# A change to a kernel

A Trainium2 kernel in raw Bass. Each change is traced through the code before it is run; then its result is given, and at the end why.

## The kernel

This version passes the check below. Parts that the changes do not touch are left out, as marked.

~~~python
from contextlib import ExitStack
import numpy as np
import concourse.bass as bass
from concourse import mybir
F32 = mybir.dt.float32
F16 = mybir.dt.float16
U32 = mybir.dt.uint32
ALU = mybir.AluOpType
ACT = mybir.ActivationFunctionType
B, C, IMG, P = 64, 3, 224, 16
SIDE = IMG // P
NPATCH = SIDE * SIDE
HALF = NPATCH // 2
SEQ = NPATCH + 1
D = 192
DH = D // 2
KH, KW = P, P // 2 + 1
NFREQ = KH * KW
FCH = NFREQ // 2
NST = 64
E, HE, HS = 8, 192, 768
EPS = 1e-5
SCALE = 16.0
GI = 4
# ... lines 25 to 32 stand in the diff
CG = 8
NCG = D // CG
TC = NPATCH
# ... lines 36 to 42 stand in the diff
LAST_NT = 3
NBLK = NTOK // BT + 1
# ... lines 45 to 72 left out
def pixel_fold():
# ... lines 74 to 81 left out
    first = [p for p, _ in pairs] + selfs[:2]
    second = [q for _, q in pairs] + selfs[:2]
    return first, second, len(pairs), selfs[2:]
def dft_constants():
    first, _, npairs, rest = pixel_fold()
    kh, kw = np.meshgrid(np.arange(KH), np.arange(KW), indexing="ij")
    kh, kw = kh.reshape(-1), kw.reshape(-1)
    def col(p):
        return np.cos(2 * np.pi * ((kh * p[0] + kw * p[1]) % P) / P) / P
# ... lines 91 to 108 stand in the diff
def pieces_of(region, shapes):
    views, at = [], 0
# ... lines 111 to 119 left out
    assert at <= region.shape[1]
    return views
# ... lines 122 to 128 stand in the diff
    queue.dma_start(tile[HALF:HALF + 1].rearrange("p q c t -> p (q c) t"),
                    bass.AP(taps.tensor, n * (CG * RW) + SKIP, [(RW * D, 1), (RW, CG), (1, TC)])).then_inc(landed, 16)
def embed(nc, io, u, area, taps, resid, mixed, consts, early_in, row_out, yc, spare, weights):
    with ExitStack() as ctx:
        def sb(name, shape, dt=F32):
            return ctx.enter_context(nc.sbuf_tensor(name, shape, dt))
        def sem(name):
            return ctx.enter_context(nc.semaphore(name))
        free = [u[:, k, b:b + B // 4].rearrange("p b d -> p (b d)") for k in range(2) for b in (B // 2, 3 * B // 4)]
        ssm, v, p, q, t1, t2, t4, t8, t14, ta, tb = pieces_of(
# ... lines 139 to 141 left out
        sr, si = pieces_of(free[2], ((2, KA // 2, DH),) * 2)
        zpd, = pieces_of(free[3], ((2, DH, KA),))
# ... lines 144 to 153 stand in the diff
        hc = sb("hc", [3, D])
        cst = sb("cst", [3, 6])
        cmv = sb("cmv", [3, 2])
        cve = sb("cve", [3, 1])
# ... lines 158 to 344 stand in the diff
            for c in range(C):
                for k in range(2):
                    nc.tensor.matmul(psw[:, c // 2, (c % 2) * D:(c % 2 + 1) * D], fa[0:FCH, k, :], pws[0:FCH, k, c, :],
# ... lines 348 to 352 left out
            last.then_inc(s["wps_ready"], 1)
            def tap_products(g, m):
                half, n = divmod((g - KG) * GI + m, NCG // 2)
                part = slice(half * NST, (half + 1) * NST)
                ch = slice(n * CG, (n + 1) * CG)
                for k in range(2):
                    last = nc.tensor.matmul(psk[g % 2][:, m], zpd[part, k, ch].rearrange("n d a -> n (d a)"),
                                            zqd[part, k, ch].rearrange("n d b -> n (d b)"),
# ... lines 361 to 389 stand in the diff
        def _(dve):
            n = [0]
# ... lines 392 to 407 left out
            def twice(o, t):
                nc.vector.tensor_scalar(p[:, 0], t[:, 0], 2.0, None, ALU.add)
                step(nc.vector.tensor_copy(p[:, 1], t[:, 1]))
                cmul(o, t, p)
# ... lines 412 to 424 left out
            def coefficients():
# ... lines 426 to 437 left out
                tt(q[:, 2], q[:, 3], q[:, 2], ALU.subtract)
                nc.vector.tensor_tensor(zp[:, 0, 0], q[:, 0], v[:, 0], ALU.mult)
                tt(zp[:, 1, 0], q[:, 2], v[:, 0], ALU.mult)
# ... lines 441 to 474 stand in the diff
                    dve.sem_inc(s["powers_ready"], 1)
            def fold(g):
                for c in range(C):
                    n = C * g + c
# ... lines 479 to 501 stand in the diff
                for n in range(2 * GI):
# ... lines 503 to 513 stand in the diff
            step(nc.vector.tensor_scalar(v, v, 1.0 / 16, None, ALU.mult))
            order = 8
            step(nc.vector.tensor_scalar(p, v, 1.0 / order, None, ALU.mult))
            step(nc.vector.tensor_scalar(p[:, 0], p[:, 0], 1.0, None, ALU.add))
            dve.wait_ge(s["loaded_w"], 64)
            step(nc.vector.scalar_tensor_tensor(out=fw[0:FCH], in0=freq[0:FCH, 0], scalar=SCALE, in1=freq[0:FCH, 1],
                                                op0=ALU.mult, op1=ALU.mult))
# ... lines 521 to 553 stand in the diff
                                           op0=ALU.mult, op1=ALU.mult).then_inc(s["yc_ready"], 1)
def store_mixed(queue, y, mixed, n, done, first, last):
    for q in range(2):
        rows = mixed[2 * n + q].rearrange("(b l) d -> b (l d)", l=SEQ)[first:last, DQ:SEQ * DQ]
        queue.dma_start(rows, y[q * B + first:q * B + last].rearrange("p l d -> p (l d)")).then_inc(done, 16)
def mix(nc, u, area, y_stored, taps, mixed, early_in, row_out, spare, block_stored, io, weights):
    with ExitStack() as ctx:
        def sb(name, shape, dt=F32):
            return ctx.enter_context(nc.sbuf_tensor(name, shape, dt))
        def sem(name):
            return ctx.enter_context(nc.semaphore(name))
# ... lines 565 to 570 left out
        ps = ctx.enter_context(nc.psum_tensor("conv", [128, 4, 512], F32))
        t_in = [sem(f"t_in{i}") for i in range(NTAP)]
        conv0, conv1, y0, y1 = (sem(n) for n in ("conv0", "conv1", "y0", "y1"))
        block = ctx.enter_context(nc.Block())
# ... lines 575 to 577 left out
        def _(sp):
# ... lines 579 to 624 left out
        def _(act):
            for n in range(NCG):
                if n == HG:
                    act.wait_ge(y0, HG)
                    act.wait_ge(y1, HG)
                    store_mixed(act, y[0], mixed, 0, block_stored, 0, FIRST_IMAGES)
                act.wait_ge(conv0, n + 1)
                nc.scalar.mul(out_view(n, 0), sums(n, 0), 1.0 / SCALE).then_inc(y0, 1)
            act.wait_ge(y0, NCG)
            act.wait_ge(y1, NCG)
            store_mixed(act, y[1], mixed, 1, block_stored, 0, BLOCK_IMAGES)
            store_mixed(act, y[1], mixed, 1, y_stored, BLOCK_IMAGES, FIRST_IMAGES)
        @block.vector
        def _(dve):
            for n in range(NCG):
                dve.wait_ge(conv1, n + 1)
                nc.vector.tensor_scalar(out_view(n, 1), sums(n, 1), 1.0 / SCALE, None, ALU.mult).then_inc(y1, 1)
# ... lines 642 to 645 left out
    at, width = weight_pieces()[n]
    queue.dma_start(weights["stage"][n % 2][:, 0:width], io["w_all"][:, at:at + width]).then_inc(weights["in"][n % 2], 16)
def load_constants(nc, io, ctx):
    def sb(name, shape, dt=F32):
        return ctx.enter_context(nc.sbuf_tensor(name, shape, dt))
    k = {"w_r": sb("wrf", [128, 2, E + 1]),
         "ident": sb("ident", [128, 128], F16),
         "tri": sb("tri", [128, 128], F16),
         "iota": sb("iota", [128, NT, E]),
         "sgb": sb("sgb", [128, NT, E + 1]),
         "ids": sb("ids", [128, (NBLK + 1) * NT], U32),
         "ctab": sb("ctab", [128, table_fields()[1]]),
# ... lines 658 to 684 left out
    at = n - (0, OWN, OWN + SPARE)[part]
    return t["sums"][part][:, at:at + nt]
def shared_expert(nc, io, t, spare, area, block_stored, y_stored, weights, resid, mixed, routed, out, consts):
    with ExitStack() as ctx:
        def sb(name, shape, dt=F32):
            return ctx.enter_context(nc.sbuf_tensor(name, shape, dt))
        def sem(name):
            return ctx.enter_context(nc.semaphore(name))
        w, ident = t["w"], t["ident"]
# ... lines 694 to 696 left out
        wrf, tri, ids, ctab = (consts[n] for n in ("w_r", "tri", "ids", "ctab"))
        ones = sb("ones", [128, 128], F16)
        fields, _ = table_fields()
# ... lines 700 to 703 left out
        iota, sgb = consts["iota"], consts["sgb"]
        mhalf = sb("mhalf2", [128, NT, 1])
        eps = sb("eps2", [128, NT, 1])
# ... lines 707 to 717 left out
        mv = sb("mv2", [128, NT, 2])
        ve = sb("ve2", [128, NT, 1])
        rs = sb("rs2", [128, NT, 1])
        nm = sb("nm2", [128, NT, 1])
        nb = sb("nb2", [128, NT, 1])
# ... lines 723 to 774 left out
        block = ctx.enter_context(nc.Block())
# ... lines 776 to 836 left out
        def _(pe):
# ... lines 838 to 866 left out
            def up(c):
# ... lines 868 to 870 left out
                for k, (ps, done) in enumerate(((psg, "g_ps"), (psu, "u_ps"))):
# ... lines 872 to 876 left out
                    last.then_inc(s[done], 1)
            def down(c):
                b, m = divmod(c, NSH)
                pe.wait_ge(s["hl_ready"], c + 1)
                for t in range(NT):
# ... lines 882 to 886 left out
                    for a, (hx, k) in enumerate(prods):
                        last = nc.tensor.matmul(o, hx[m % 2][:, ts], wd[k][:, m],
# ... lines 889 to 895 stand in the diff
            router(0, NT)
# ... lines 897 to 912 left out
            for c in (NSH * NOW - 2, NSH * NOW - 1):
# ... lines 914 to 920 stand in the diff
            def normal(b, nt):
                act.wait_ge(s["nb_ready"], b + 1)
# ... lines 923 to 927 left out
            def x_high(b, nt):
# ... lines 929 to 932 left out
                nc.scalar.copy(xs[b % NR][:, 0:nt, 0:D], xn[:, 0:nt]).then_inc(s["xhi_ready"], 1)
            def x_out(b, nt):
# ... lines 935 to 942 left out
                nc.scalar.copy(xt[b % XR][:, 2, 0:nt * 128], px16[1][:, 0:nt * 128]).then_inc(s["xt_a"], 1)
            def tanh(b, nt):
                act.wait_ge(s["route"], ROUTE * b + 3)
                nc.scalar.activation(th[:, 0:nt], z[:, 0:nt], ACT.Tanh, scale=0.5).then_inc(s["th_ready"], 1)
            def silu(c):
# ... lines 948 to 950 left out
                nc.scalar.activation(sg[c % 2][:], psg[:, c % 2], ACT.Silu, scale=1.0 / SCALE).then_inc(s["sg_ready"], 1)
# ... lines 952 to 985 left out
        def _(pool):
# ... lines 987 to 991 left out
            def rstd(b, nt):
                pool.wait_ge(s["mv_ready"], b + 1)
                nc.gpsimd.tensor_tensor(ve[:, 0:nt], mv[:, 0:nt, 1:2], eps[:, 0:nt], ALU.add).then_inc(s["ve_ready"], 1)
                pool.wait_ge(s["ve_ready"], b + 1)
                if b:
                    pool.wait_ge(s["xn_ready"], b)
                nc.gpsimd.tensor_tensor(rs[:, 0:nt], ve[:, 0:nt], mhalf[:, 0:nt], ALU.pow).then_inc(s["rs_ready"], 1)
                pool.wait_ge(s["rs_ready"], b + 1)
                pool.wait_ge(s["nm_ready"], b + 1)
                nc.gpsimd.tensor_tensor(nb[:, 0:nt], nm[:, 0:nt], rs[:, 0:nt], ALU.mult).then_inc(s["nb_ready"], 1)
# ... lines 1002 to 1007 left out
            def send(b, t):
                q = b % NR
                if t == 0:
# ... lines 1011 to 1013 left out
                    nc.gpsimd.tensor_tensor(carry[:], eps[:, 0], eps[:, 0], ALU.add).then_inc(s["carried"], 1)
# ... lines 1015 to 1039 left out
                tiles_sent = sum(tiles(b) for b in range(q, NBLK, NR))
                pool.wait_ge(s[f"sent{q}"], 32 * tiles_sent)
# ... lines 1042 to 1048 stand in the diff
                dve.wait_ge(s[f"rows_in{q}"], 40 * (b - q) + 80)
                if b * NT >= OWN:
# ... lines 1051 to 1057 left out
                last.then_inc(s["stats_ready"], 1)
                dve.wait_ge(s["memsets"], 4)
                dve.wait_ge(s["stats_ready"], b + 1)
                if b:
                    dve.wait_ge(s["nb_ready"], b)
                for i in range(nt):
                    last = nc.vector.bn_aggr(mv[:, i], st[:, i])
                last.then_inc(s["mv_ready"], 1)
                dve.wait_ge(s["mv_ready"], b + 1)
                nc.vector.tensor_scalar(nm[:, 0:nt], mv[:, 0:nt, 0:1], -1.0, None, ALU.mult).then_inc(s["nm_ready"], 1)
# ... lines 1068 to 1070 left out
            def logits(b, q, nt):
                dve.wait_ge(s["lg_ps"], b + 1)
                src = psx[:, 1, 256:256 + 16 * nt].rearrange("p (t e) -> p t e", e=16)[:, :, 0:E + 1]
# ... lines 1074 to 1079 left out
                nc.vector.tensor_tensor(z[:, 0:nt, 0:1], m8[:, 0:nt, 0:1], m8[:, 0:nt, 1:2],
                                        ALU.subtract).then_inc(s["route"], 1)
# ... lines 1082 to 1177 left out
            def low(c):
                dve.wait_ge(s["hh_ready"], c + 1)
                nc.vector.tensor_tensor(hl[c % 2][:], hf[c % 2][:], hh[c % 2][:],
                                        ALU.subtract).then_inc(s["hl_ready"], 1)
# ... lines 1182 to 1237 left out
        def sb(name, shape, dt=F32):
            return ctx.enter_context(nc.sbuf_tensor("unit_" + name, shape, dt))
        w, ident = t["w"], t["ident"]
# ... lines 1241 to 1269 left out
        block = ctx.enter_context(nc.Block())
# ... lines 1271 to 1286 left out
        def _(sp):
            n = pairs(nc.sync)
            def load(i, q):
                wait(sp, "xt_ps", 2 * (i - 1))
                wait(sp, "words_ready", i - 1)
                at = table(nc.sync, 0, i)
                sp.dma_start(xu[q][:], routed[bass.ds(at, UNIT)].rearrange("(t p) d -> p t d", p=128)
                             ).then_inc(s[f"x_in{q}"], 16)
            schedule(n, sp, load)
            load(2 * n, 0)
# ... lines 1297 to 1465 left out
def finish(nc, t, weights, parts, out):
    with ExitStack() as ctx:
        def sb(name, shape, dt=F32):
            return ctx.enter_context(nc.sbuf_tensor("end_" + name, shape, dt))
# ... lines 1470 to 1486 left out
        block = ctx.enter_context(nc.Block())
# ... lines 1488 to 1496 left out
            def store(b):
                sp.wait_ge(all_added, b + 1)
                sums, lo = sums_of(t, b, tiles(b)), 0
                if b == NBLK - 1:
                    old = (NBLK - 1) * BT - LAST_START
                    sp.dma_start(out[LAST_START + old:LAST_START + 128], sums[old:128, 0]).then_inc(stored, 16)
                    lo, sums = 1, sums[:, 1:]
                    n[0] += 1
                rows = out[start(b) + lo * 128:start(b) + tiles(b) * 128].rearrange("(t p) d -> p t d", p=128)
                sp.dma_start(rows, sums).then_inc(stored, 16)
                n[0] += 1
# ... lines 1508 to 1550 left out
        def _(act):
            for c in range(CHUNKS + 1):
                if c < CHUNKS:
                    n = place(c)[2] * 128
                    act.wait_ge(g_ps, c + 1)
                    if c >= 2:
                        act.wait_ge(hf_ready, c - 1)
                    nc.scalar.activation(sg[c % 2][:, 0:n], psg[:, c % 2, 0:n], ACT.Silu,
                                         scale=1.0 / SCALE).then_inc(sg_ready, 1)
                if c >= 1:
                    n = place(c - 1)[2] * 128
                    act.wait_ge(hf_ready, c)
                    if c >= 3:
                        act.wait_ge(down_ps, c - 2)
                    nc.scalar.copy(hh[(c - 1) % 2][:, 0:n], hf[(c - 1) % 2][:, 0:n]).then_inc(hh_ready, 1)
        @block.gpsimd
        def _(pool):
            for b in range(NBLK):
                i, nt = b % RING, tiles(b)
                pool.wait_ge(y_in[i], 32 * (b // RING + 1))
                nc.gpsimd.tensor_tensor(y[i][:, 0, 0:nt], y[i][:, 0, 0:nt], y[i][:, 1, 0:nt],
                                        ALU.add).then_inc(pair_added, 1)
        @block.vector
        def _(dve):
# ... lines 1575 to 1582 left out
            def low(c):
                i, n = c % 2, place(c)[2] * 128
                dve.wait_ge(hh_ready, c + 1)
                nc.vector.tensor_tensor(hl[i][:, 0:n], hf[i][:, 0:n], hh[i][:, 0:n],
                                        ALU.subtract).then_inc(hl_ready, 1)
# ... lines 1588 to 1603 left out
            done = 0
# ... lines 1605 to 1617 left out
def build(nc, io, out):
    taps = nc.dram_tensor("taps", (D, RW), F32, kind="Internal").ap()
    resid = nc.dram_tensor("resid", (NTOK, D), F32, kind="Internal").ap()
    mixed = nc.dram_tensor("mixed", (4, NTOK, DQ), F32, kind="Internal").ap()
    routed = nc.dram_tensor("routed", (XROWS, RX // 2), U32, kind="Internal").ap()
    parts = nc.dram_tensor("parts", (2 * NTOK, D), F32, kind="Internal").ap()
    with ExitStack() as outer:
        y_stored = outer.enter_context(nc.semaphore("y_stored"))
        area = outer.enter_context(nc.sbuf_tensor("area", [128, AREA], F32))
        spare = outer.enter_context(nc.sbuf_tensor("spare", [128, NPATCH * DQ], F32))
        consts = load_constants(nc, io, outer)
        weights = {"stage": [outer.enter_context(nc.sbuf_tensor(f"stage{i}", [128, W_EXPERT], F32)) for i in range(2)],
                   "in": [outer.enter_context(nc.semaphore(f"stage_in{i}")) for i in range(2)]}
        block_stored = outer.enter_context(nc.semaphore("block_stored"))
        row_out = outer.enter_context(nc.semaphore("row_out"))
        early_in = [outer.enter_context(nc.semaphore(f"early_in{i}")) for i in range(NEARLY)]
        with ExitStack() as ctx:
            u = ctx.enter_context(nc.sbuf_tensor("u", [128, 2, B, D], F32))
            yc = ctx.enter_context(nc.sbuf_tensor("yc", [1, D], F32))
            embed(nc, io, u, area, taps, resid, mixed, consts, early_in, row_out, yc, spare, weights)
            mix(nc, u, area, y_stored, taps, mixed, early_in, row_out, spare, block_stored, io, weights)
# ... lines 1639 to 1648 stand in the diff
    return {"fa": fa, "fx": fx, "signs": signs, "iota": np.ascontiguousarray(iota),
            "ids": np.concatenate(ids, 1).astype(np.uint32), "ctab": table_constants(),
            "ident": np.eye(128, dtype=np.float16), "tri": np.triu(np.ones((128, 128)), 1).astype(np.float16)}
# ... lines 1652 to 1654 left out
    fields, at = {}, 0
# ... lines 1656 to 1670 left out
    for name, (at, width) in fields.items():
        t[:, at:at + width] = values[name]
    return t
def layout(inputs):
    g = {k.replace("L0_", ""): np.asarray(v) for k, v in inputs.items()}
    first, second, _, rest = pixel_fold()
    x = g["x"].reshape(B, C, SIDE, P, SIDE, P).transpose(1, 3, 5, 0, 2, 4).reshape(C, P * P, NG, GT)
    def pick(pix):
        return x[:, [r * P + s for r, s in pix]]
# ... lines 1680 to 1686 stand in the diff
    ww = np.tile(g["tok_freq_weight_w"], KH).reshape(2, FCH)
    a["freq"] = np.stack([wh, ww]).transpose(2, 0, 1)
    pos = g["tok_position_embeddings"][0]
    bias = np.broadcast_to(g["tok_proj_b"], (HALF, 2, D))
# ... lines 1691 to 1709 left out
    sgb = np.zeros((128, NT, E + 1), np.float32)
# ... lines 1711 to 1714 left out
def kernel(**inputs):
# ... lines 1716 to 1719 left out
    arrays, io = {}, {}
    for name, a in layout(inputs).items():
        arrays[f"in_{name}_dram"] = a
        io[name] = nc.dram_tensor(f"in_{name}_dram", a.shape, _mybir.dt.from_np(a.dtype), kind="ExternalInput").ap()
# ... lines 1724 to 1727 left out
~~~

## The check

Each version is built for the chip and then run in the instruction-level simulator with its race detector on. The run must end, and the outputs must be finite and agree with the reference within bounds. A version can fail by a data race, a semaphore race, a deadlock, NaN or inf, wrong values, a read of memory that it has not written, or a refusal by the build. The simulator fills memory that was never written with NaN and refuses most reads of bytes that still belong to an earlier tile.

## Change 1, to the kernel above

~~~diff
--- before.py
+++ after.py
@@ -25,8 +25,9 @@
 NG = B // GI
 GT = GI * NPATCH
 ROWS = 128
-NX = 18
-NSLOT = 6
+NX = 6
+NSLOT = 9
+NH = 3
 QG, RQ = 4, 32
 KA, KB = 15, 14
 KL = KA * KB
@@ -36,7 +37,7 @@
 DQ = DH // 2
 SKIP = KL - SEQ
 RW = SKIP + 1 + HALF + TC
-AREA = max(2 * NSLOT * GT, NPATCH * DQ)
+AREA = max(12 * GT, NPATCH * DQ)
 NEARLY = AREA // (CG * TC)
 NTOK = B * SEQ
 BT, NT = 512, 4
@@ -91,18 +92,18 @@
     fa = np.stack([col(p) * (1.0 if n < npairs else 0.5) for n, p in enumerate(first)], 1)
     fx = np.zeros((NFREQ, C, ROWS))
     for c in range(C):
-        for rep in range(3):
-            for k, p in enumerate(rest):
-                for j in range(QG):
-                    fx[:, c, RQ * j + rep * 6 + c * 2 + k] = col(p)
+        for k, p in enumerate(rest):
+            for j in range(QG):
+                fx[:, c, RQ * j + c * 2 + k] = col(p)
     fa = fa.reshape(2, FCH, ROWS).transpose(1, 0, 2)
     fx = fx.reshape(2, FCH, C, ROWS).transpose(1, 0, 2, 3)
     return np.ascontiguousarray(fa, np.float32), np.ascontiguousarray(fx, np.float32)
-def pixel_slots(area):
-    at = [area[:, n * GT:(n + 1) * GT] for n in range(2 * NSLOT)]
+def pixel_slots(area, spare):
+    held = AREA // GT
+    at = [area[:, n * GT:(n + 1) * GT] for n in range(held)]
+    at += [spare[:, n * GT:(n + 1) * GT] for n in range(2 * NSLOT - held)]
     return at[0::2], at[1::2]
-def load_pixels(sp, io, x_in, area, g, c):
-    xa, xb = pixel_slots(area)
+def load_pixels(sp, io, x_in, xa, xb, g, c):
     n = C * g + c
     for dst, src in ((xa, "xa"), (xb, "xb")):
         sp.dma_start(dst[n % NSLOT], io[src][g, :, c]).then_inc(x_in[n % NSLOT], 16)
@@ -122,7 +123,7 @@
 def toeplitz_slots(area):
     size = CG * TC
     return [area[0:HALF + 1, i * size:(i + 1) * size].rearrange("p (q c t) -> p q c t", q=2, c=CG // 2)
-            for i in range(NEARLY)]
+            for i in [*range(NEARLY // 2, NEARLY), *range(NEARLY // 2)]]
 def load_toeplitz(queue, taps, tile, n, landed):
     queue.dma_start(tile[0:HALF].rearrange("p q c t -> p (q c) t"),
                     bass.AP(taps.tensor, n * (CG * RW) + SKIP + 1, [(1, HALF), (RW, CG), (1, TC)])).then_inc(landed, 16)
@@ -144,10 +145,10 @@
         zp = zpd.rearrange("p k d a -> p k a d")[:, :, ::-1]
         fa, pw, pws, freq, fw = pieces_of(free[3], ((2, ROWS), (2, C, D), (2, C, D), (2, 2), (2,)))
         fx, = pieces_of(free[2], ((2, C, ROWS),))
-        w_hi = sb("w_hi", [ROWS, C + 1, D], F16)
-        w_lo = sb("w_lo", [ROWS, C, D], F16)
-        w_x = sb("w_x", [ROWS, D], F16)
-        signs = sb("signs", [ROWS, 2])
+        w32 = sb("w32", [ROWS, C + 1, D])
+        w_of = sb("w_of", [ROWS, QG, D])
+        ident = sb("ident32", [HALF, HALF])
+        signs = sb("signs", [ROWS, QG])
         kf = sb("kf", [CG * KA, NCG, CG * KB])
         zero = sb("zero", [DH, RW - KL])
         cl = sb("cl", [3, 2, D])
@@ -158,187 +159,174 @@
         crs = sb("crs", [3, 1])
         uc = sb("uc", [3, D])
         k0 = sb("k0", [1, D])
-        xa, xb = pixel_slots(area)
+        xa, xb = pixel_slots(area, spare)
         xe = [x[:, 0:GT] for x in weights["stage"]]
-        half = spare[:, 0:4 * C * GT // 2 + 4 * GT // 2].bitcast(F16)
-        xh = [half[:, i * C * GT:(i + 1) * C * GT].rearrange("p (c t) -> p c t", c=C) for i in range(2)]
-        xl = [half[:, i * C * GT:(i + 1) * C * GT].rearrange("p (c t) -> p c t", c=C) for i in (2, 3)]
-        eh = [half[:, (4 * C + i) * GT:(4 * C + i + 1) * GT] for i in range(2)]
-        es = [half[:, (4 * C + i) * GT:(4 * C + i + 1) * GT] for i in (2, 3)]
         add = sb("add", [HALF, 2, D])
         pos = sb("pos", [HALF, 2, D])
-        at = 4 * C * GT // 2 + 4 * GT // 2
+        at = 2 * NSLOT * GT - AREA
         size = GI * 2 * D
         h = [spare[0:HALF, at + i * size:at + (i + 1) * size].rearrange("p (m k d) -> p m k d", m=GI, k=2)
-             for i in range(2)]
+             for i in range(NH)]
         st = sb("st", [HALF, GI * 2, 6])
-        mv = [sb(f"mv{i}", [HALF, GI * 2, 2]) for i in range(2)]
+        mv = [sb(f"e_mv{i}", [HALF, GI * 2, 2]) for i in range(NH)]
         mhalf = sb("mhalf", [HALF, GI * 2, 1])
-        eps = sb("eps", [HALF, GI * 2, 1])
-        none = sb("none", [HALF, GI * 2, 1])
-        ve = sb("ve", [HALF, GI * 2, 1])
-        mr = sb("mr", [HALF, GI * 2, 1])
-        rs = [sb(f"rs{i}", [HALF, GI * 2, 1]) for i in range(2)]
-        nb = [sb(f"nb{i}", [HALF, GI * 2, 1]) for i in range(2)]
+        ve = [sb(f"e_ve{i}", [HALF, GI * 2, 1]) for i in range(NH)]
+        nm = [sb(f"e_nm{i}", [HALF, GI * 2, 1]) for i in range(NH)]
+        rs = [sb(f"e_rs{i}", [HALF, GI * 2, 1]) for i in range(NH)]
+        nb = [sb(f"e_nb{i}", [HALF, GI * 2, 1]) for i in range(NH)]
         ps = ctx.enter_context(nc.psum_tensor("ps", [128, 2 * GI, 512], F32))
         psw = ps[:, GI:GI + 2, 0:2 * D]
         psk = [ps[0:CG * KA, i * GI:(i + 1) * GI, 2 * D:2 * D + CG * KB] for i in range(2)]
-        names = ("loaded_w", "loaded_a", "loaded_c", "pos_in", "pws_ready", "wps_ready", "whi_ready", "w_ready",
+        names = ("loaded_w", "loaded_a", "loaded_c", "pos_in", "pws_ready", "wps_ready", "w_ready", "add_ready",
                  "cmv_ready", "cve_ready", "uc_ready", "vector_done", "powers_ready",
-                 "kf_ready", "zero_ready", "taps_out", "k0_in", "yc_ready", "out_done",
-                 "folded", "xh_ready", "xl_ready", "eh_ready", "es_ready", "tokens_ready",
-                 "h_ready", "stats_ready", "mv_ready", "ve_ready", "rs_ready", "mr_ready", "nb_ready", "const_ready",
-                 "u_ready", "h_out0", "h_out1")
+                 "kf_ready", "zero_ready", "taps_out", "taps_rest", "k0_in", "yc_ready", "out_done",
+                 "folded", "tokens_ready", "h_ready", "stats_ready", "mv_ready", "ve_ready", "rs_ready", "nb_ready",
+                 "const_ready", "u_ready", "h_out0", "h_out1", "h_out2")
         s = {name: sem(name) for name in names}
         x_in = [sem(f"x_in{i}") for i in range(NSLOT)]
         e_in = [sem(f"e_in{i}") for i in range(2)]
-        KG, NK = 5, NCG // GI
+        KG, NK = 8, NCG // GI
         block = ctx.enter_context(nc.Block())
         @block.sync
         def _(sp):
             def load_rest(m):
                 sp.dma_start(xe[m % 2][:], io["xe"][m]).then_inc(e_in[m % 2], 16)
-            def taps_rows():
+            def taps_rows(first, last, done):
+                sp.wait_ge(s["kf_ready"], -(-last // GI))
                 for i in range(CG):
-                    dst = bass.AP(taps.tensor, i * RW, [(KB, KA), (CG * RW, NCG), (1, KB)])
-                    sp.dma_start(dst, kf[i * KA:(i + 1) * KA, :, i * KB:(i + 1) * KB]).then_inc(s["taps_out"], 16)
+                    dst = bass.AP(taps.tensor, (first * CG + i) * RW, [(KB, KA), (CG * RW, last - first), (1, KB)])
+                    sp.dma_start(dst, kf[i * KA:(i + 1) * KA, first:last, i * KB:(i + 1) * KB]).then_inc(s[done], 16)
+            for dst, src in ((freq, "freq"), (pw, "pw"), (fa, "fa"), (fx, "fx")):
+                sp.dma_start(dst[0:FCH], io[src][:]).then_inc(s["loaded_w"], 16)
+            for n in range(C):
+                load_pixels(sp, io, x_in, xa, xb, 0, n)
+            load_rest(0)
+            for n in range(C, NSLOT):
+                load_pixels(sp, io, x_in, xa, xb, n // C, n % C)
+            load_rest(1)
+            sp.wait_ge(s["zero_ready"], 1)
+            for n in range(2):
+                sp.dma_start(taps[n * DH:(n + 1) * DH, KL:RW], zero[:]).then_inc(s["taps_out"], 16)
+            ready = -(-NEARLY // GI) * GI
+            for g in range(NG):
+                if g % QG == 0 and g >= 2 * QG:
+                    sp.wait_ge(s["tokens_ready"], GI * QG * (g // QG - 1))
+                    load_rest(g // QG)
+                if g == KG + NK:
+                    taps_rows(0, ready, "taps_out")
+                for c in range(C):
+                    n = C * g + c
+                    if n >= NSLOT:
+                        if c == 0:
+                            sp.wait_ge(s["tokens_ready"], GI * (g - NSLOT // C + 1))
+                        sp.wait_ge(s["folded"], n - NSLOT + 1)
+                        load_pixels(sp, io, x_in, xa, xb, g, c)
+            taps_rows(ready, NCG, "taps_rest")
+            sp.wait_ge(s["tokens_ready"], GI * (KG + NK))
+            sp.wait_ge(s["uc_ready"], 1)
+            sp.dma_start(u[HALF:HALF + 1, 0], uc[0:1].unsqueeze(1).to_broadcast([1, B, D])).then_inc(s["out_done"], 16)
+            sp.dma_start(resid.rearrange("(b l) d -> l b d", l=SEQ)[0:1],
+                         hc[0:1, :].unsqueeze(1).to_broadcast([1, B, D])).then_inc(s["out_done"], 16)
+            sp.wait_ge(s["taps_out"], 16 * (2 + CG))
+            for n, tile in enumerate(toeplitz_slots(area)):
+                if n == NEARLY // 2:
+                    sp.wait_ge(s["tokens_ready"], GI * NG)
+                load_toeplitz(sp, taps, tile, n, early_in[n])
+            sp.wait_ge(s["out_done"], 16 * 2)
+        @block.scalar
+        def _(act):
+            act.dma_start(ssm, io["ssm"][:]).then_inc(s["loaded_a"], 16)
+            act.dma_start(cl[:], io["cls"][:]).then_inc(s["loaded_c"], 16)
+            act.dma_start(signs[:], io["signs"][:]).then_inc(s["loaded_c"], 16)
+            act.dma_start(consts["ident"][:], io["ident"][:]).then_inc(s["loaded_c"], 16)
+            act.dma_start(add[:], io["pos"][0]).then_inc(s["pos_in"], 16)
+            act.dma_start(pos[:], io["pos"][1]).then_inc(s["pos_in"], 16)
             def taps_first():
                 with nc.allow_non_contiguous_dma(reason="one tap of each channel"):
                     for n in range(2):
                         for q in range(2):
                             rows = taps[n * DH:(n + 1) * DH, KL - 1].rearrange("(g q c) -> q g c", q=2, c=CG // 2)
                             dst = k0[:, n * DH + q * DQ:n * DH + (q + 1) * DQ]
-                            sp.dma_start(dst.rearrange("p (g c) -> p g c", c=CG // 2),
+                            act.dma_start(dst.rearrange("p (g c) -> p g c", c=CG // 2),
                                          rows[q:q + 1]).then_inc(s["k0_in"], 16)
-            for dst, src in ((freq, "freq"), (pw, "pw"), (fa, "fa"), (fx, "fx")):
-                sp.dma_start(dst[0:FCH], io[src][:]).then_inc(s["loaded_w"], 16)
-            for n in range(C):
-                load_pixels(sp, io, x_in, area, 0, n)
-            load_rest(0)
-            for n in range(C, NSLOT):
-                load_pixels(sp, io, x_in, area, n // C, n % C)
-            load_rest(1)
-            sp.wait_ge(s["zero_ready"], 1)
-            for n in range(2):
-                sp.dma_start(taps[n * DH:(n + 1) * DH, KL:RW], zero[:]).then_inc(s["taps_out"], 16)
-            for g in range(NG):
-                if g % QG == 0 and g >= 2 * QG:
-                    sp.wait_ge(s["es_ready"], g // QG - 1)
-                    load_rest(g // QG)
-                for c in range(C):
-                    n = C * g + c
-                    if n >= NSLOT:
-                        sp.wait_ge(s["xl_ready"], n - NSLOT + 1)
-                        load_pixels(sp, io, x_in, area, g, c)
-            sp.wait_ge(s["kf_ready"], NK)
-            taps_rows()
-            sp.wait_ge(s["uc_ready"], 1)
-            sp.dma_start(u[HALF:HALF + 1, 0], uc[0:1].unsqueeze(1).to_broadcast([1, B, D])).then_inc(s["out_done"], 16)
-            sp.dma_start(resid.rearrange("(b l) d -> l b d", l=SEQ)[0:1],
-                         hc[0:1, :].unsqueeze(1).to_broadcast([1, B, D])).then_inc(s["out_done"], 16)
-            sp.wait_ge(s["taps_out"], 16 * (2 + CG))
-            taps_first()
-            sp.wait_ge(s["xl_ready"], C * NG)
-            for n, tile in enumerate(toeplitz_slots(area)):
-                load_toeplitz(sp, taps, tile, n, early_in[n])
-            sp.wait_ge(s["yc_ready"], 1)
-            for c in range(4):
-                sp.dma_start(mixed[c].rearrange("(b l) d -> l b d", l=SEQ)[0:1],
-                             yc[0:1, c * DQ:(c + 1) * DQ].unsqueeze(1).to_broadcast([1, B, DQ])
-                             ).then_inc(row_out, 16)
-            sp.wait_ge(s["out_done"], 16 * 2)
-        @block.scalar
-        def _(act):
-            act.dma_start(ssm, io["ssm"][:]).then_inc(s["loaded_a"], 16)
-            act.dma_start(cl[:], io["cls"][:]).then_inc(s["loaded_c"], 16)
-            act.dma_start(signs[:], io["signs"][:]).then_inc(s["loaded_c"], 16)
-            act.dma_start(add[:], io["pos"][0]).then_inc(s["pos_in"], 16)
-            act.dma_start(pos[:], io["pos"][1]).then_inc(s["pos_in"], 16)
-            def split(g):
-                for c in range(C):
-                    n = C * g + c
-                    act.wait_ge(s["folded"], n + 1)
-                    if g >= 2 and c == 0:
-                        act.wait_ge(s["tokens_ready"], GI * (g - 1))
-                    nc.scalar.copy(xh[g % 2][:, c], xa[n % NSLOT][:]).then_inc(s["xh_ready"], 1)
-            def rest_high(m):
-                act.wait_ge(e_in[m % 2], 16 * (m // 2 + 1))
-                nc.scalar.copy(eh[m % 2][:], xe[m % 2][:]).then_inc(s["eh_ready"], 1)
+            def evict(g):
+                i = g % NH
+                if g >= NH:
+                    act.wait_ge(s[f"h_out{i}"], 32 * (g // NH))
+                    act.wait_ge(s["u_ready"], g - NH + 1)
+                    act.wait_ge(s["stats_ready"], g - NH + 1)
+                for m in range(GI):
+                    act.wait_ge(s["tokens_ready"], GI * g + m + 1)
+                    nc.scalar.mul(h[i][:, m].rearrange("p k d -> p (k d)"), ps[0:HALF, GI * (g % 2) + m, 0:2 * D],
+                                  1.0 / SCALE).then_inc(s["h_ready"], 1)
             def store(g):
                 act.wait_ge(s["h_ready"], GI * (g + 1))
                 rows = resid.rearrange("(b l) d -> b l d", l=SEQ)[GI * g:GI * (g + 1), 1:SEQ]
                 for k in range(2):
                     act.dma_start(rows[:, k * HALF:(k + 1) * HALF].rearrange("b l d -> l b d"),
-                                  h[g % 2][:, :, k]).then_inc(s[f"h_out{g % 2}"], 16)
+                                  h[g % NH][:, :, k]).then_inc(s[f"h_out{g % NH}"], 16)
             def normal(g):
                 act.wait_ge(s["nb_ready"], g + 1)
                 if g == NG // 2:
                     act.wait_ge(s["powers_ready"], 1)
                 if g == 3 * NG // 4:
                     act.wait_ge(s["tokens_ready"], GI * (KG + NK))
-                for n in range(2 * GI):
-                    last = nc.scalar.activation(u[0:HALF, n % 2, GI * g + n // 2], h[g % 2][:, n // 2, n % 2],
-                                                ACT.Identity, bias=nb[g % 2][:, n], scale=rs[g % 2][:, n])
+                for n in range(2 * GI if g < NG - 1 else GI):
+                    last = nc.scalar.activation(u[0:HALF, n % 2, GI * g + n // 2], h[g % NH][:, n // 2, n % 2],
+                                                ACT.Identity, bias=nb[g % NH][:, n], scale=rs[g % NH][:, n])
                 last.then_inc(s["u_ready"], 1)
             def taps_out_of(r):
-                act.wait_ge(s["h_ready"], GI * (KG + r + 1))
                 nc.scalar.copy(kf[:, r * GI:(r + 1) * GI], psk[(KG + r) % 2]).then_inc(s["kf_ready"], 1)
+            act.wait_ge(s["loaded_c"], 48)
+            nc.scalar.copy(ident[:], consts["ident"][0:HALF, 0:HALF])
             act.wait_ge(s["wps_ready"], 1)
-            nc.scalar.copy(w_hi[:].rearrange("p (i c) e -> p i (c e)", i=2), psw).then_inc(s["whi_ready"], 1)
+            nc.scalar.copy(w32[:].rearrange("p (i c) e -> p i (c e)", i=2), psw).then_inc(s["w_ready"], 1)
+            act.wait_ge(s["w_ready"], 1)
+            for j in range(QG):
+                last = nc.scalar.mul(w_of[:, j], w32[:, C], signs[:, j:j + 1])
+            last.then_inc(s["w_ready"], 1)
             for step in range(NG + 3):
-                if step < NG and step % QG == 0:
-                    rest_high(step // QG)
-                if step < NG:
-                    split(step)
-                if 0 <= step - 2 < NG:
-                    store(step - 2)
                 if 0 <= step - 3 < NG:
                     normal(step - 3)
-                if 0 <= step - 2 - KG < NK:
-                    taps_out_of(step - 2 - KG)
+                if 0 <= step - 1 < NG:
+                    evict(step - 1)
+                if 0 <= step - 1 - KG < NK:
+                    taps_out_of(step - 1 - KG)
+                if 0 <= step - 2 < NG - 1:
+                    store(step - 2)
+                if step == NG:
+                    store(NG - 1)
+                    act.wait_ge(s["taps_rest"], 16 * CG)
+                    taps_first()
                 if step >= NG:
-                    for name in (("w_r", "ident", "tri"), ("iota", "sgb"), ("ids", "ctab"))[step - NG]:
+                    for name in (("w_r", "tri"), ("iota", "sgb"), ("ids", "ctab"))[step - NG]:
                         act.dma_start(consts[name][:], io[name][:]).then_inc(consts["in"], 16)
-            for i in range(2):
-                act.wait_ge(s[f"h_out{i}"], 16 * NG)
+            act.wait_ge(s["yc_ready"], 1)
+            for c in range(4):
+                act.dma_start(mixed[c].rearrange("(b l) d -> l b d", l=SEQ)[0:1],
+                              yc[0:1, c * DQ:(c + 1) * DQ].unsqueeze(1).to_broadcast([1, B, DQ])
+                              ).then_inc(row_out, 16)
+            for i in range(NH):
+                act.wait_ge(s[f"h_out{i}"], 32 * len(range(i, NG, NH)))
         @block.gpsimd
         def _(pool):
-            def low(g):
-                for c in range(C):
-                    n = C * g + c
-                    pool.wait_ge(s["xh_ready"], n + 1)
-                    nc.gpsimd.tensor_tensor(xl[g % 2][:, c], xa[n % NSLOT][:], xh[g % 2][:, c],
-                                            ALU.subtract).then_inc(s["xl_ready"], 1)
             def rstd(g):
-                i = g % 2
-                pool.wait_ge(s["mv_ready"], g + 1)
-                if g >= 1:
-                    pool.wait_ge(s["rs_ready"], g)
-                nc.gpsimd.tensor_tensor(ve[:], mv[i][:, :, 1:2], eps[:], ALU.add).then_inc(s["ve_ready"], 1)
+                i = g % NH
                 pool.wait_ge(s["ve_ready"], g + 1)
-                if g >= 2:
-                    pool.wait_ge(s["u_ready"], g - 1)
-                nc.gpsimd.tensor_tensor(rs[i][:], ve[:], mhalf[:], ALU.pow).then_inc(s["rs_ready"], 1)
+                if g >= NH:
+                    pool.wait_ge(s["u_ready"], g - NH + 1)
+                nc.gpsimd.tensor_tensor(rs[i][:], ve[i][:], mhalf[:], ALU.pow).then_inc(s["rs_ready"], 1)
                 pool.wait_ge(s["rs_ready"], g + 1)
-                if g >= 1:
-                    pool.wait_ge(s["nb_ready"], g)
-                nc.gpsimd.tensor_tensor(mr[:], mv[i][:, :, 0:1], rs[i][:], ALU.mult).then_inc(s["mr_ready"], 1)
-                pool.wait_ge(s["mr_ready"], g + 1)
-                nc.gpsimd.tensor_tensor(nb[i][:], none[:], mr[:], ALU.subtract).then_inc(s["nb_ready"], 1)
+                nc.gpsimd.tensor_tensor(nb[i][:], nm[i][:], rs[i][:], ALU.mult).then_inc(s["nb_ready"], 1)
             nc.gpsimd.memset(zero[:], 0.0).then_inc(s["zero_ready"], 1)
             nc.gpsimd.memset(mhalf[:], -0.5).then_inc(s["const_ready"], 1)
-            nc.gpsimd.memset(eps[:], EPS).then_inc(s["const_ready"], 1)
-            nc.gpsimd.memset(none[:], 0.0).then_inc(s["const_ready"], 1)
-            pool.wait_ge(s["const_ready"], 3)
+            pool.wait_ge(s["const_ready"], 1)
             pool.wait_ge(s["cmv_ready"], 1)
             nc.gpsimd.tensor_scalar(cve[:], cmv[:, 1:2], EPS, None, ALU.add).then_inc(s["cve_ready"], 1)
             pool.wait_ge(s["cve_ready"], 1)
             nc.gpsimd.tensor_tensor(crs[:], cve[:], mhalf[0:3, 0], ALU.pow).then_inc(s["cve_ready"], 1)
-            for step in range(NG + 3):
-                if 0 <= step - 3 < NG:
-                    rstd(step - 3)
-                if step < NG:
-                    low(step)
+            for g in range(NG):
+                rstd(g)
         @block.tensor
         def _(pe):
             pe.wait_ge(s["pws_ready"], 1)
@@ -361,29 +349,32 @@
                                             start=(k == 0), stop=(k == 1))
                 return last
             for g in range(NG):
-                i, j = g % 2, g % QG
-                p = slice(RQ * j, RQ * j + NX)
+                i, j, e = g % 2, g % QG, g // QG
                 if g == 0:
-                    pe.wait_ge(s["w_ready"], 1)
-                pe.wait_ge(s["xl_ready"], C * g + C)
-                pe.wait_ge(s["es_ready"], g // QG + 1)
+                    pe.wait_ge(s["w_ready"], 2)
+                    pe.wait_ge(s["add_ready"], 1)
+                if j == 0:
+                    pe.wait_ge(e_in[e % 2], 16 * (e // 2 + 1))
+                pe.wait_ge(s["folded"], C * g + C)
                 for m in range(GI):
                     bank = GI * i + m
                     if g >= 2:
                         pe.wait_ge(s["h_ready"], GI * (g - 2) + m + 1)
                     if m == 0 and KG <= g - 2 < KG + NK:
                         pe.wait_ge(s["kf_ready"], g - 1 - KG)
-                    if m == 0 and g == KG:
-                        pe.wait_ge(s["powers_ready"], 1)
+                    nc.tensor.matmul(ps[0:HALF, bank, 0:2 * D], ident[:], add[:].rearrange("p k d -> p (k d)"),
+                                     start=True, stop=False, skip_group_check=True)
                     for k in range(2):
                         out = ps[0:HALF, bank, k * D:(k + 1) * D]
                         t = slice((2 * m + k) * HALF, (2 * m + k + 1) * HALF)
                         for c in range(C):
-                            nc.tensor.matmul(out, xh[i][:, c, t], w_hi[:, c], start=(c == 0), stop=False)
-                            nc.tensor.matmul(out, xh[i][:, c, t], w_lo[:, c], start=False, stop=False)
-                            nc.tensor.matmul(out, xl[i][:, c, t], w_hi[:, c], start=False, stop=False)
-                        last = nc.tensor.matmul(out, es[g // QG % 2][p, t], w_x[p], start=False, stop=True)
+                            nc.tensor.matmul(out, xa[(C * g + c) % NSLOT][:, t], w32[:, c], start=False, stop=False,
+                                             skip_group_check=True)
+                        last = nc.tensor.matmul(out, xe[e % 2][:, t], w_of[:, j], start=False, stop=True,
+                                                skip_group_check=True)
                     if KG <= g < KG + NK:
+                        if m == 0 and g == KG:
+                            pe.wait_ge(s["powers_ready"], 1)
                         last = tap_products(g, m)
                     last.then_inc(s["tokens_ready"], 1)
         @block.vector
@@ -441,34 +432,39 @@
             def chain(at):
                 if at == 0:
                     cmul(t1, v, p)
-                    for _ in range(4):
+                    for _ in range(2):
+                        twice(t1, t1)
+                if at == 1:
+                    for _ in range(2):
                         twice(t1, t1)
                     coefficients()
-                if at == 1:
+                if at == 2:
                     twice(t2, t1)
                     twice(t4, t2)
                     twice(t8, t4)
+                if at == 3:
                     both(ta, t8, t4)
                     both(t14, ta, t2)
                     step(nc.vector.tensor_scalar(t14[:, 1], t14[:, 1], -1.0, None, ALU.mult))
-                if at == 2:
                     nc.vector.memset(zq[:, 0, 0], 1.0)
                     nc.vector.memset(zq[:, 1, 0], 0.0)
                     for m, t in ((1, t1), (2, t2), (4, t4), (8, t8)):
                         power(zq, m, t)
+                if at == 4:
                     raised(zq, 3, zq[:, :, 2], 1, 1)
                     raised(zq, 5, zq[:, :, 4], 1, 3)
                     raised(zq, 9, zq[:, :, 8], 1, 5)
-                if at == 3:
+                if at == 5:
                     power(tb.unsqueeze(2), 0, t14)
                     raised(zp, 1, tb, 0, 1)
                     twice(t1, t14)
                     power(tb.unsqueeze(2), 0, t1)
                     raised(zp, 2, tb, 0, 2)
+                if at == 6:
                     twice(t2, t1)
                     power(tb.unsqueeze(2), 0, t2)
                     raised(zp, 4, tb, 0, 4)
-                if at == 4:
+                if at == 7:
                     twice(t4, t2)
                     power(tb.unsqueeze(2), 0, t4)
                     raised(zp, 8, tb, 0, 7)
@@ -479,23 +475,8 @@
                     dve.wait_ge(x_in[n % NSLOT], 32 * (n // NSLOT + 1))
                     nc.vector.tensor_tensor(xa[n % NSLOT][:], xa[n % NSLOT][:], xb[n % NSLOT][:],
                                             ALU.add).then_inc(s["folded"], 1)
-            def low_rows(m):
-                dve.wait_ge(s["eh_ready"], m + 1)
-                if m >= 2:
-                    dve.wait_ge(s["tokens_ready"], GI * QG * (m - 1))
-                nc.vector.scalar_tensor_tensor(out=es[m % 2][:], in0=eh[m % 2][:], scalar=signs[:, 1:2],
-                                               in1=xe[m % 2][:], op0=ALU.mult, op1=ALU.add).then_inc(s["es_ready"], 1)
             def finish(g):
-                i = g % 2
-                if g >= 2:
-                    dve.wait_ge(s[f"h_out{i}"], 32 * (g // 2))
-                    dve.wait_ge(s["u_ready"], g - 1)
-                for m in range(GI):
-                    dve.wait_ge(s["tokens_ready"], GI * g + m + 1)
-                    nc.vector.scalar_tensor_tensor(
-                        out=h[i][:, m].rearrange("p k d -> p (k d)"), in0=ps[0:HALF, GI * i + m, 0:2 * D],
-                        scalar=1.0 / SCALE, in1=add[:].rearrange("p k d -> p (k d)"),
-                        op0=ALU.mult, op1=ALU.add).then_inc(s["h_ready"], 1)
+                i = g % NH
                 dve.wait_ge(s["h_ready"], GI * (g + 1))
                 if g >= 1:
                     dve.wait_ge(s["mv_ready"], g)
@@ -503,11 +484,14 @@
                     last = nc.vector.bn_stats(st[:, n], h[i][:, n // 2, n % 2])
                 last.then_inc(s["stats_ready"], 1)
                 dve.wait_ge(s["stats_ready"], g + 1)
-                if g >= 2:
-                    dve.wait_ge(s["nb_ready"], g - 1)
+                if g >= NH:
+                    dve.wait_ge(s["nb_ready"], g - NH + 1)
                 for n in range(2 * GI):
                     last = nc.vector.bn_aggr(mv[i][:, n], st[:, n])
                 last.then_inc(s["mv_ready"], 1)
+                dve.wait_ge(s["mv_ready"], g + 1)
+                nc.vector.tensor_scalar(nm[i][:], mv[i][:, :, 0:1], -1.0, None, ALU.mult)
+                nc.vector.tensor_scalar(ve[i][:], mv[i][:, :, 1:2], EPS, None, ALU.add).then_inc(s["ve_ready"], 1)
             dve.wait_ge(s["loaded_a"], 16)
             tt(v[:, 0], are, dl, ALU.mult)
             tt(v[:, 1], aim, dl, ALU.mult)
@@ -521,33 +505,34 @@
             nc.vector.tensor_tensor(pws[0:FCH], pw[0:FCH],
                                     fw[0:FCH].unsqueeze(2).unsqueeze(3).to_broadcast([FCH, 2, C, D]),
                                     ALU.mult).then_inc(s["pws_ready"], 1)
-            dve.wait_ge(s["loaded_c"], 32)
+            dve.wait_ge(s["loaded_c"], 48)
             tt(hc[:], cl[:, 0], cl[:, 1], ALU.add)
             step(nc.vector.bn_stats(cst[:], hc[:]))
             nc.vector.bn_aggr(cmv[:], cst[:]).then_inc(s["cmv_ready"], 1)
             dve.wait_ge(s["pos_in"], 32)
             tt(add[:], add[:], pos[:], ALU.add)
+            nc.vector.tensor_scalar(add[:], add[:], SCALE, None, ALU.mult).then_inc(s["add_ready"], 1)
             for k in range(order - 1, 4, -1):
                 taylor(k)
-            dve.wait_ge(s["whi_ready"], 1)
-            nc.vector.tensor_tensor(w_lo[:, 0:2].rearrange("p c e -> p (c e)"), psw[:, 0],
-                                    w_hi[:, 0:2].rearrange("p c e -> p (c e)"), ALU.subtract)
-            nc.vector.tensor_tensor(w_lo[:, 2], psw[:, 1, 0:D], w_hi[:, 2], ALU.subtract)
-            nc.vector.scalar_tensor_tensor(out=w_x[:], in0=w_hi[:, C], scalar=signs[:, 0:1], in1=psw[:, 1, D:2 * D],
-                                           op0=ALU.mult, op1=ALU.add).then_inc(s["w_ready"], 1)
+            fold(0)
+            dve.wait_ge(s["wps_ready"], 1)
             for k in range(4, 1, -1):
                 taylor(k)
             dve.wait_ge(s["cve_ready"], 2)
             nc.vector.tensor_scalar(uc[:], hc[:], cmv[:, 0:1], crs[:], ALU.subtract, ALU.mult
                                     ).then_inc(s["uc_ready"], 1)
             for at in range(NG + 2):
-                if at < NG:
+                if 0 < at < NG:
                     fold(at)
-                    if at % QG == 0:
-                        low_rows(at // QG)
+                chain(at)
                 if 0 <= at - 2:
                     finish(at - 2)
-                chain(at)
+            g = NG - 1
+            dve.wait_ge(s["nb_ready"], NG)
+            for n in range(GI, 2 * GI):
+                last = nc.vector.tensor_scalar(u[0:HALF, n % 2, GI * g + n // 2], h[g % NH][:, n // 2, n % 2],
+                                               rs[g % NH][:, n], nb[g % NH][:, n], ALU.mult, ALU.add)
+            last.then_inc(s["u_ready"], 1)
             dve.wait_ge(s["k0_in"], 64)
             dve.wait_ge(s["uc_ready"], 1)
             nc.vector.scalar_tensor_tensor(out=yc[:], in0=k0[:], scalar=1.0 / SCALE, in1=uc[0:1, :],
@@ -889,7 +874,7 @@
                                                 start=(a == 0 and m == 0 and t % 2 == 0),
                                                 stop=(a == 2 and m == NSH - 1), skip_group_check=True)
                 last.then_inc(s["down"], 1)
-            pe.wait_ge(consts["in"], 112)
+            pe.wait_ge(consts["in"], 96)
             pe.wait_ge(s["wr_ready"], 1)
             pe.wait_ge(s["memsets"], 4)
             transposes(0, NT)
@@ -914,7 +899,7 @@
                 down(c)
         @block.scalar
         def _(act):
-            act.wait_ge(consts["in"], 112)
+            act.wait_ge(consts["in"], 96)
             nc.scalar.mul(wrf[:], wrf[:], SCALE).then_inc(s["wrf_hi"], 1)
             act.wait_ge(s["wrf_hi"], 1)
             nc.scalar.copy(wr[0][:], wrf[:]).then_inc(s["wrf_hi"], 1)
@@ -1042,7 +1027,7 @@
         @block.vector
         def _(dve):
             dve.wait_ge(s["memsets"], 4)
-            dve.wait_ge(consts["in"], 112)
+            dve.wait_ge(consts["in"], 96)
             dve.wait_ge(s["wrf_hi"], 2)
             nc.vector.tensor_tensor(wr[1][:], wrf[:], wr[0][:], ALU.subtract).then_inc(s["wr_ready"], 1)
             def add(b, q, nt):
@@ -1639,10 +1624,9 @@
         feed_forward(nc, io, spare, area, block_stored, y_stored, weights, resid, mixed, routed, parts, out, consts)
 def constants():
     fa, fx = dft_constants()
-    signs = np.zeros((ROWS, 2), np.float32)
+    signs = np.zeros((ROWS, QG), np.float32)
     for j in range(QG):
-        signs[RQ * j + 6:RQ * j + 12, 0] = -1.0
-        signs[RQ * j + 12:RQ * j + 18, 1] = -1.0
+        signs[RQ * j:RQ * j + NX, j] = 1.0
     iota = np.broadcast_to(np.arange(E, dtype=np.float32), (128, NT, E))
     slot = np.arange(NT)[None] * 128 + np.arange(128)[:, None]
     ids = [b * BT + slot for b in range(NBLK - 1)] + [LAST_START + slot, NOWHERE + 0 * slot]
@@ -1680,7 +1664,7 @@
     a = {"xa": pick(first).transpose(2, 1, 0, 3), "xb": pick(second).transpose(2, 1, 0, 3)}
     rest = pick(rest).transpose(2, 0, 1, 3).reshape(NG, 2 * C, GT)
     a["xe"] = np.zeros((NG // QG, QG, RQ, GT), np.float32)
-    a["xe"][:, :, 0:NX] = np.tile(rest, (1, 3, 1)).reshape(NG // QG, QG, NX, GT)
+    a["xe"][:, :, 0:NX] = rest.reshape(NG // QG, QG, NX, GT)
     a["xe"] = a["xe"].reshape(NG // QG, ROWS, GT)
     a["pw"] = g["tok_proj_w"].T.reshape(C, 2, FCH, D).transpose(2, 1, 0, 3)
     wh = np.repeat(g["tok_freq_weight_h"], KW).reshape(2, FCH)
~~~

### Trace

1. Hunks in order.
 - Constants: `NX` 6, `NSLOT` 9, `NH` 3, `AREA` from `12 * GT`.
 - `dft_constants`, `constants` and `layout`: one copy of the rest pixels instead of three; `signs` is [128, 4].
 - `pixel_slots` spills into `spare`. `toeplitz_slots` is reordered.
 - Allocations: `w32`, `w_of`, `ident32` and triple `e_*` statistics, with new semaphores. `KG` is 8.
 - SP: taps are written in two parts under `taps_out` and `taps_rest`; pixel and Toeplitz waits change.
 - ACT: `evict` replaces `split`; it gains `taps_first` and the `row_out` stores, and its `ident` load moves to the start.
 - Pool: only `rstd`. PE: fp32 products plus an identity product.
 - DVE: re-spaced chain, `nm`/`ve`, half of the last normalisation.
 - `consts["in"]` goes from 112 to 96.

2. Sizes. GT = 784 and AREA = max(9408, 9408) = 9408. `held` = 12, so six more tiles take `spare[0:4704]`. `h` starts at 14112 - 9408 = 4704; three blocks of 1536 end at 9312, inside 9408. Growth in SBUF is about 3.5 KiB from `w32`/`w_of` less the F16 tiles. The total cannot be formed because `W_EXPERT` is not printed.

3. Rest pixels. `fx` column 32j + 2c + k meets `rest` row 2c + k of group j. `signs[RQ*j:RQ*j+NX, j] = 1.0` leaves `w_of[:, j]` zero elsewhere, and `xe` is zero-filled above NX. All 128 rows are finite, so group 0, 6 or 15 selects only its own six rows.

4. Weights. ACT waits `loaded_c` 48 (cls, signs, ident), copies `ident`, then `w32` after `wps_ready`, waits `w_ready` 1, and makes four `mul`s, the last giving 2. PE waits `w_ready` 2, which also covers `ident` and the read of banks 4 and 5 through `psw`. `add` is scaled by 16 under `add_ready`, which PE awaits; `evict` divides it out.

5. PSUM. The identity product with `start=True` writes 384 columns on 98 partitions. The Trainium skill, page PSUM, says such a start clears bits over the whole bank and the touched quadrants and then sets them on the columns it writes, so the following products with `start=False` add. `tap_products` starts afterwards in columns 384:496; this clears bits, not data, and tokens in that bank are finished. Operands are fp32 and each output stays in one bank.

6. Do ACT and PE collide on a bank? Group g uses banks 4(g%2)+m. `evict(g)` waits `tokens_ready` 4g+m+1, incremented after the bank's last product. PE group g+2 waits `h_ready` 4g+m+1. For taps, r=0 is copied at step 9 after `evict(8)` has seen 36; PE group 10 waits `kf_ready` 1 at m=0. The last, r=5 at step 14, is awaited by group 15 as `kf_ready` 6. No collision.

7. Pixels. For n=9 (g=3), SP waits `tokens_ready` 4 and `folded` 1: group 0 is consumed. For g=15, slots 0 to 2, the waits are 52 and `folded` 37 onward; group 12 used those slots. `xe[0]` reloads at g=8 after 16 tokens. Fold n=0 awaits 32 on `x_in[0]`, both halves.

8. `h` rotation. `evict(3)` needs `h_out0` 32 (store(0), step 2), `u_ready` 1 (normal(0), step 3) and `stats_ready` 1. `evict(15)` needs 160, five stores of slot 0 (0, 3, 6, 9, 12), and `u_ready` 13 from step 15. `store(14)` and `store(15)` both issue at step 16, after `evict(15)`. The final counts are 192, 160 and 160.

9. Statistics. DVE waits `nb_ready` g-2 before rewriting `mv`, and so `nm` and `ve`; Pool reads both before that increment. `nm` and `ve` read `mv` after `mv_ready` g+1. Pool rewrites `rs`/`nb` after `u_ready` g-2. DVE's extra `u_ready` increment follows `nb_ready` 16, after every wait on `u_ready` shown, so it meets none early. Its u writes at b 62 and 63 come after `h_ready` 64, when the PE reads of the power tables are over.

10. Cycles. `normal(12)` at step 15 waits `tokens_ready` 56. Group 13 needs `evict(11)` and `kf_ready` 4, both at step 12, and `fold(13)`; none needs step 15. SP at g=14 waits `kf_ready` 2. `powers_ready` is expected from chain(7), before `fold(8)`. No cycle.

11. Early Toeplitz tiles. The order is area positions 3, 4, 5, 0, 1, 2. Positions 3 to 5 hold pixel slots 3 to 5, last used by g=13 (n=39..41), covered by 56. Positions 0 to 2 hold slots 0 to 2, used by g=15, covered by 64. They read channels 0 to 47; `taps_rows(0, 8)` wrote 0 to 63 and SP waits `taps_out` 160.

12. Is `taps_first` ordered after all its sources? It reads `taps[n * DH:(n + 1) * DH, KL - 1]` for n=0 and 1, which is column 209 of all 192 channels. ACT waits only `act.wait_ge(s["taps_rest"], 16 * CG)`, 128. That semaphore belongs to `taps_rows(ready, NCG, "taps_rest")`, channels 64 to 191. Channels 0 to 63 are written by `taps_rows(0, ready, "taps_out")`, whose pattern [(14, 15), (8·308, 8), (1, 14)] covers columns 0 to 209. Their eight DMAs increment `taps_out`, which ACT never awaits.

13. Could the order come from elsewhere? SP issues the second part without waiting on `taps_out`; between the parts it waits only on `tokens_ready`, `folded` and `kf_ready`, none fed by those DMAs. SP's wait for 160 comes later and signals nothing to ACT. The Trainium skill, page DMA, says completion is not FIFO per issuing engine and that a dependent DMA must wait on the first one's semaphore. It also says an increment lands after earlier writes of that same SDMA engine; both parts have an outermost dim of 15, so silicon may well order them. A detector that goes by semaphores sees no edge between the SP write and the ACT read.

14. Remaining places. `consts["in"]` now has six loads, 96, matching the three changed waits. The `row_out` stores follow `yc_ready`, which needs `k0_in` 64, issued by ACT at step 16 before ACT waits: no cycle.

15. Weighing. Everything traced closes except the read of `taps` channels 0 to 63 by ACT's queue, unordered by any semaphore with SP's writes under `taps_out`. The forecast is a DRAM data race there. The doubt is whether the detector accepts same-queue order among SP's DMAs; values would probably be right.

Verdict before the run: it fails with a data race (chance of passing: 33 in 100).

### Result

The version passed the check. It also gave the right result on a Trainium2 chip.

## Why change 1 passed

A near version failed with a data race:

~~~text
RaceCondition: Single-core race (core 0)
WRITE(u) without proper synchronization with prior op READ(u) which is PE instruction #7, but this WRITE is only synchronized with PE instructions through #0.
Prior Instruction I-744 :  PE Matmult out=[dt.float32@ps_set+2752:[[4096, 128], [1, 192]]] in=[dt.float32@u_set+22912:[[24576, 72], [1, 192]], dt.float32@u_set+18432:[[24576, 72], [1, 128]]] start_tensor_calc=True stop_tensor_calc=False tile_size=(128, 128) tile_position=(0, 0) 
[cut]
~~~

From that version to this one:

~~~diff
--- before.py
+++ after.py
@@ -516,4 +516,5 @@
                 taylor(k)
             fold(0)
+            dve.wait_ge(s["wps_ready"], 1)
             for k in range(4, 1, -1):
                 taylor(k)
~~~

The rearrangement could most easily have broken at reused bytes in `u`. `fx` shares `free[2]` with `sr` and `si`; `fa`, `pw` and `pws` share `free[3]` with `zpd`. PE must finish the pattern-weight products before DVE writes the recurrence tables there.

The removed DVE wait on `whi_ready` gave that order indirectly, because ACT made that copy after `wps_ready`. The change deletes it together with `w_lo` and `w_x`, and puts `dve.wait_ge(s["wps_ready"], 1)` after `fold(0)`.

The near version lacks only that line. Its message names a PE read with operands at `u` elements 18432 and 22912. From the printed shapes these are the start of `free[2]`, hence `fx`, and 21504 + 256 + 1152 = 22912, hence `pws`. The output at 2752 is the column block of `w32[:, C]`. The write is not named; likely it is DVE's, into `sr`/`si` or `zpd`. It was ordered only through PE #0, not #7.

The rule comes from the message: a write needs an order after the earlier read. The skill's overview also says engines are ordered only by semaphores.

The trace in hindsight. Step 12 found that ACT waits `act.wait_ge(s["taps_rest"], 16 * CG)` and not `taps_out`. Step 15 turned this into a race by assuming that order needs a wait on the first part's own semaphore.

Step 13 held the facts for the answer, but its last sentence, that a detector sees no edge between the SP write and the ACT read, does not fit the passing run. Both parts leave on SP's queue with 15 partitions of `kf` against an outermost count of 15, so k = 15. The DMA page puts both on the lowest-numbered 15 engines, and each engine's increment lands after all its earlier writes. Full `taps_rest` therefore covers the first part. The `zero` rows start at `KL`, and column `KL - 1` is not theirs. The simulator's acceptance fits this, though its exact DMA rule is not shown.

Step 2 gave about 3.5 KiB of growth to `w32`/`w_of` less the F16 tiles. Those alone give 6144 - 3072 = 3072 bytes; `ident32` and the added statistics tiles bring most of the rest. The verdict did not rest on it.

Step 4 followed `wps_ready` to ACT only. No step asked who may overwrite `fx` and `pws` once the `whi_ready` wait was gone. The `free[2]` and `free[3]` lines and the removed DVE wait show that question.

To carry over. When a removed computation takes a wait with it, list every aliased buffer that this wait also protected and find the replacement. Before calling two HWDGE transfers of one queue unordered, work out k and the engines of both, since a full later count covers earlier writes on those same engines.
